# State-space mixer layer followed by shared and routed experts

A Trainium2 kernel in raw Bass, and a series of changes to it. Each change is traced through the code, then its result is given.

The kernel runs a state-space mixer over BATCH = 4 sequences and then shared and routed experts, as five engine programs that are ordered only by the semaphores in `S`. In the mixer, slot `j` of a batch takes in pair `j`, works on pair `j - 1` and finishes pair `j - 2`, with `g = b * PAIRS + j`; most of its buffers have two halves picked by `par`. The routed experts walk ETILES = 160 tiles in groups of DEEP = 4, and each tile uses one of four slots of `ew`, `ew_hi` and `ew_lo`. Operands are split into a high part, mostly made by the scalar engine, and a low part, made by the vector or pool engine. The vector engine first adds `START[name]` once to each listed semaphore, so a wait for `START[name] + k` asks for k increments made by the work itself.

## The inputs

The reference program's inputs, by name, type and shape:

~~~text
L0_attn_input_states: float32 [4, 512, 256]
L0_attn_mask: int32 [1, 1, 256]
L0_attn_W_in: float32 [8512, 256]
L0_attn_conv_w: float32 [4352, 4]
L0_attn_conv_b: float32 [4352]
L0_attn_dt_bias: float32 [64]
L0_attn_A_log: float32 [64]
L0_attn_D: float32 [64]
L0_attn_norm_w: float32 [4096]
L0_attn_W_out: float32 [256, 4096]
L0_ffn_gate_w: float32 [64, 256]
L0_ffn_experts_w1: float32 [64, 176, 256]
L0_ffn_experts_w2: float32 [64, 256, 176]
L0_ffn_shared_gate_up: float32 [704, 256]
L0_ffn_shared_down: float32 [256, 352]
L0_c: float32 [4, 256]
L0_wmod: float32 [256, 1536]
~~~

## The kernel

This version passes the check below. Parts that the changes do not touch are left out, as marked.

~~~python
from contextlib import ExitStack
import numpy as np
import concourse.bass as bass
from concourse import mybir
P = 128
F32 = mybir.dt.float32
F32R = mybir.dt.float32r
U32 = mybir.dt.uint32
ALU = mybir.AluOpType
ACT = mybir.ActivationFunctionType
AX_X = mybir.AxisListType.X
BATCH, SEQ, EMB = 4, 512, 256
HEADS, HEAD_DIM, STATE, TAPS, CHUNK = 64, 64, 128, 4, 32
INTER = HEADS * HEAD_DIM
EXPERTS, EXP_INNER, TOP_K = 64, 176, 6
SHARED_INNER = 2 * EXP_INNER
EPS = 1e-5
TOKENS = BATCH * SEQ
KE = EMB // P
TILES = SEQ // P
PAIRS = INTER // P
CPT = P // CHUNK
SEG = HEADS * CHUNK
SEG_UNIT = 2 * SEQ
UNITS_PER_TILE = SEG // SEG_UNIT
HPU = SEG_UNIT // CHUNK
IN_COLS = 2 * KE * P
NW_AT, D_AT, TAP_AT = 0, 1, 2
SCALARS = TAP_AT + TAPS + 1
W1_COLS = KE * EXP_INNER
IHALF = EXP_INNER // 2
ECOLS = W1_COLS + 2 * EMB
HALVES = 2
BPH = BATCH // HALVES
SH_CHUNKS = -(-SHARED_INNER // P)
UNITS = SH_CHUNKS * BPH
GTILES = TOKENS // P
ETILES = (TOKENS * TOP_K) // P + EXPERTS
EROWS = ETILES * P
DEEP = 4
ZERO_COLS = EROWS * EMB // (BATCH * PAIRS // 2 * P)
TINY = -1.0
def constants():
    k = np.arange(P)
    same = (k[:, None] // CHUNK) == (k[None, :] // CHUNK)
    ident = np.eye(P)
    later = same & (k[:, None] > k[None, :])
    upto = (k[:, None] % CHUNK) <= np.arange(CHUNK)
    return np.concatenate([ident, later, same, upto, (upto - 1.0) * 1e30, np.ones((P, P))], 1).astype(np.float32)
def routing_constants():
    k = np.arange(P)
    return np.concatenate([k[:, None] < k[None, :], (k[:, None] <= k[None, :])[:, :EXPERTS],
                           np.tile(np.arange(ETILES), (P, 1)), np.tile(np.arange(GTILES) * P, (P, 1))], 1).astype(np.float32)
def program(nc, x_t, in_w, out_w, scalars, bc_w, bc_conv, dt_w, dt_bias, a_log, c_t, mod_w, gate_w, shared_w,
            shared_d, expert_w, const, route_const, grouped, outputs, out_t):
    ctx = ExitStack()
    with ctx:
        def sem(name):
            return ctx.enter_context(nc.semaphore(name))
        START = {"wi_lo": 2, "wo_lo": 2, "gate": 2, "y_done": 2, "out_mm": 2, "y_sq": 2, "y_hi": 2, "attn_res": 1,
# ... lines 61 to 65 left out
        def sb(name, shape, dt=F32, on=ctx):
            return on.enter_context(nc.sbuf_tensor(name, shape, dt))
        CONSTS = 4 * P + 2 * CHUNK
# ... lines 69 to 97 left out
        RC = P + EXPERTS + ETILES + GTILES
# ... lines 99 to 203 left out
        bank = [ctx.enter_context(nc.psum_tensor(f"bank{i}", [P, SEQ], F32)) for i in range(8)]
# ... lines 205 to 210 left out
        S = {}
# ... lines 212 to 226 left out
        def tile_pair(a, n, h):
            return a[bass.ds((DEEP * n + 2 * h) * P, 2 * P), :].rearrange("(t p) n -> p t n", p=P)
        def modcol(which, k, b):
            return mod[:, which * KE + k, bass.ds(b, 1)]
        grouped_rows = grouped.rearrange("(r n) -> r n", n=EMB)
        SETUP = 17 * 16
        @block.sync
        def _(sp):
            for dst, src in ((consts[:, :], const), (cvec[:, :, :], c_t), (modw[:, :, :], mod_w),
                             (scal[:, :, :], scalars), (bcw[:, :, :, :], bc_w), (bcc[:, :, :], bc_conv),
                             (dtw[:, :, :], dt_w), (dtb[:, :], dt_bias),
                             (alog[:, :], a_log.partition_broadcast(P)), (gatew[:, :, :], gate_w),
                             (rconst[:, :], route_const), (shw[:, :, :], shared_w), (shd[:, :, :], shared_d)):
                sp.dma_start(dst, src).then_inc(S["setup"], 16)
            for b in range(BATCH):
                x = slice(b * SEQ, (b + 1) * SEQ)
                sp.dma_start(x_all[:, :, x], x_t[:, :, x]).then_inc(S["setup"], 16)
            sp.wait_ge(S["zeros_set"], 1)
            def load_in(b, j, par):
                sp.wait_ge(S["wi_lo"], START["wi_lo"] + b * PAIRS + j - 1)
                sp.dma_start(wi[:, par, :], in_w[bass.ds(j, 1), :, :].rearrange("a p n -> p (a n)"))\
                    .then_inc(S[f"wi{par}"], 16)
            def load_out(b, j, par):
                sp.wait_ge(S["wo_lo"], START["wo_lo"] + b * PAIRS + j - 1)
                sp.dma_start(wo[:, par, :], out_w[bass.ds(j, 1), :, :].rearrange("a p n -> p (a n)"))\
                    .then_inc(S[f"wo{par}"], 16)
            def fill_zeros(b, jj):
                sp.dma_start(grouped.rearrange("(c p n) -> c p n", p=P, n=ZERO_COLS)
                             [bass.ds(b * (PAIRS // 2) + jj, 1), :, :].rearrange("a p n -> p (a n)"), zeros_out[:, :])\
                    .then_inc(S["xs_zero"], 16)
            with sp.Fori(0, BATCH) as b:
                for par in range(2):
                    load_in(b, par, par)
                with sp.Fori(0, PAIRS // 2 - 1) as jj:
                    for par in range(2):
                        load_in(b, 2 * jj + 2 + par, par)
                        load_out(b, 2 * jj + par, par)
                    fill_zeros(b, jj)
                for par in range(2):
                    load_out(b, PAIRS - 2 + par, par)
                fill_zeros(b, PAIRS // 2 - 1)
            def load(n, h):
                i_ = DEEP * n + 2 * h
                owners = [sp.value_load(owner_no[0:1, bass.ds(i_ + c, 1)], min_val=0, max_val=EXPERTS - 1) for c in range(2)]
                for c, e in enumerate(owners):
                    sp.wait_ge(S["w_lo"], START["w_lo"] + i_ + c - 3)
                    sp.wait_ge(S["w2_lo"], START["w2_lo"] + i_ + c - 3)
                    sp.dma_start(ew[:, 2 * h + c, :], expert_w[bass.ds(e, 1), :, :].rearrange("a p n -> p (a n)"))\
                        .then_inc(S[f"w_in{2 * h + c}"], 16)
            def store(n, h):
                sp.wait_ge(S["row_done"], START["row_done"] + DEEP * n + 2 * h + 2)
                sp.dma_start(tile_pair(outputs, n, h), y_rows[:, 2 * h:2 * h + 2, :]).then_inc(S[f"row_out{h}"], 16)
            sp.wait_ge(S["owners"], 1)
            for n in range(2):
                for h in range(2):
                    load(n, h)
            with sp.Fori(1, ETILES // DEEP - 1) as n:
                for h in range(2):
                    store(n - 1, h)
                    load(n + 1, h)
            for n in (ETILES // DEEP - 2, ETILES // DEEP - 1):
                for h in range(2):
                    store(n, h)
            for b in range(BATCH):
                sp.wait_ge(S["final"], START["final"] + (b + 1) * TILES * KE)
                sp.dma_start(out_t[:, :, b * SEQ:(b + 1) * SEQ], x_all[:, :, b * SEQ:(b + 1) * SEQ]).then_inc(S["stored"], 16)
            sp.wait_ge(S["stored"], 16 * BATCH)
        @block.tensor
        def _(pe):
            mm = nc.tensor.matmul
            def split_mm(out, w_hi, w_lo, x_hi, x_lo, first, last):
                mm(out, w_hi, x_hi, start=first, stop=False)
                mm(out, w_hi, x_lo, start=False, stop=False)
                return mm(out, w_lo, x_hi, start=False, stop=last)
            def norm(phase):
                def mean(b):
                    r = phase * BATCH + b
                    if r >= 2:
                        pe.wait_ge(S["centred"], (r - 1) * KE)
                    for k in range(KE):
                        i = mm(p_mean[r % 2][:, :], ones, x_all[:, k, b * SEQ:(b + 1) * SEQ], start=k == 0, stop=k == KE - 1)
                    i.then_inc(S["mean"], 1)
                mean(0)
                for b in range(BATCH):
                    r = phase * BATCH + b
                    if b + 1 < BATCH:
                        mean(b + 1)
                    pe.wait_ge(S["squared"], r + 1)
                    if r >= 2:
                        pe.wait_ge(S["var_eps"], r - 1)
                    for k in range(KE):
                        i = mm(p_var[r % 2][:, :], ones, xsq[:, r % 2, k, :], start=k == 0, stop=k == KE - 1)
                    i.then_inc(S["variance"], 1)
            def slot(b, j, par, do_in=True, do_mid=True, do_out="mid"):
                g = b * PAIRS + j
                x = bass.ds(b * SEQ, SEQ)
                if do_in:
                    pe.wait_ge(S["wi_lo"], START["wi_lo"] + g + 1)
                    pe.wait_ge(S["taps"], START["taps"] + (TAPS - 1) * g)
                    for k in range(KE):
                        w = slice((KE + k) * P, (KE + k + 1) * P)
                        i = split_mm(p_hid[:, :], wi_hi[:, par, w], wi_lo[:, par, w], h_hi[:, k, x], h_lo[:, k, x],
                                     k == 0, k == KE - 1)
                    i.then_inc(S["hid"], 1)
                if do_mid:
                    q = 1 - par
                    pe.wait_ge(S["silu_x"], g)
                    pe.wait_ge(S["xt_done"], START["xt_done"] + g - 1)
                    for t in range(TILES):
                        i = nc.tensor.transpose(p_turn[:, t * P:(t + 1) * P], xf[:, q, t * P:(t + 1) * P], ident)
                    i.then_inc(S["turned"], 1)
                if do_in:
                    pe.wait_ge(S["silu_g"], START["silu_g"] + g)
                    for k in range(KE):
                        w = slice(k * P, (k + 1) * P)
                        i = split_mm(p_gate[:, :], wi_hi[:, par, w], wi_lo[:, par, w], h_hi[:, k, x], h_lo[:, k, x],
                                     k == 0, k == KE - 1)
                    i.then_inc(S["gate"], 1)
                if do_mid:
                    pe.wait_ge(S["xt_done"], START["xt_done"] + g)
                    pe.wait_ge(S["m_done"], g)
                    pe.wait_ge(S["y_skip"], START["y_skip"] + g - 1)
                    for t in range(TILES):
                        for hd in range(2):
                            i = mm(p_y[:, t * P:(t + 1) * P], xt[:, t, hd * HEAD_DIM:hd * HEAD_DIM + P], m[:, t, hd, :],
                                   start=hd == 0, stop=hd == 1)
                    i.then_inc(S["ssm"], 1)
                if do_out:
                    pe.wait_ge(S["y_lo"], g - 1)
                    pe.wait_ge(S["wo_lo"], START["wo_lo"] + g - 1)
                    for k in range(KE):
                        w = slice(k * P, (k + 1) * P)
                        i = split_mm(p_out[k][:, :], wo_hi[:, par, w], wo_lo[:, par, w], y_hi[:, par, :], y_lo[:, par, :],
                                     do_out == "first", do_out == "last")
                    i.then_inc(S["out_mm"], 1)
# ... lines 362 to 371 left out
            with pe.Fori(0, BATCH) as b:
# ... lines 373 to 375 left out
                for p, hi, lo, done in ((p_turn, dtw_hi, dtw_lo, "dt_mm"), (p_hid, bcw_hi[:, 0], bcw_lo[:, 0], "bc_mm"),
                                        (p_gate, bcw_hi[:, 1], bcw_lo[:, 1], "bc_mm")):
                    for k in range(KE):
                        i = split_mm(p[:, :], hi[:, k, :], lo[:, k, :], h_hi[:, k, x], h_lo[:, k, x],
                                     k == 0, k == KE - 1)
                    i.then_inc(S[done], 1)
                pe.wait_ge(S["dt_plus"], b + 1)
                for t in range(TILES):
# ... lines 384 to 390 left out
                with pe.Fori(0, TILES) as t:
                    for n in range(UNITS_PER_TILE):
                        r = (b * TILES + t) * UNITS_PER_TILE + n
                        pe.wait_ge(S["mov_lo"], r + 1)
                        for c in range(2):
# ... lines 396 to 401 left out
                            mm(bank[4 * n + c][:, :], ident_r, mask_r[:, None, :].broadcast_to([P, HPU // 2, CHUNK]),
                               start=False, stop=True).then_inc(S["seg_mm"], 1)
                            mm(bank[4 * n + 2 + c][:, :], same_r, hi, start=True, stop=False)
                            mm(bank[4 * n + 2 + c][:, :], same_r, lo, start=False, stop=False)
# ... lines 406 to 420 left out
                slot(b, PAIRS + 1, 1, do_in=False, do_mid=False, do_out="last")
                pe.wait_ge(S["ssq_done"], START["ssq_done"] + (b + 1) * PAIRS)
                mm(p_hid[:, :], ones, ssq[:, :], start=True, stop=True).then_inc(S["ssq_mm"], 1)
            pe.wait_ge(S["attn_res"], START["attn_res"] + BATCH * KE)
            norm(1)
# ... lines 426 to 456 left out
            mm(p_offset[0:EXPERTS, EXPERTS:EXPERTS + 8], upto_e[0:EXPERTS, :], tiles_row[0:EXPERTS, 0:8],
               start=True, stop=True).then_inc(S["offset_mm"], 1)
            pe.wait_ge(S["passed"], 1)
            mm(p_owner[:, 0:ETILES], ones[0:EXPERTS, :], passed[0:EXPERTS, :], start=True, stop=True)\
# ... lines 461 to 464 left out
            def down(u, w_hi, w_lo, rows, q, first=False, last=False):
                hi, lo = hw_hi[0:rows, q, :], hw_lo[0:rows, q, :]
                pe.wait_ge(S["hw_hi"], START["hw_hi"] + u + 1)
                for k in range(KE):
                    w = slice(k * P, (k + 1) * P)
                    mm(p_moe[q * KE + k][:, :], w_hi[0:rows, w], hi, start=first, stop=False)
                    mm(p_moe[q * KE + k][:, :], w_lo[0:rows, w], hi, start=False, stop=False)
                pe.wait_ge(S["weighted"], START["weighted"] + u + 1)
                for k in range(KE):
                    i = mm(p_moe[q * KE + k][:, :], w_hi[0:rows, k * P:(k + 1) * P], lo, start=False, stop=last)
                i.then_inc(S["expert_mm"], 1)
            with pe.Fori(0, HALVES) as hf:
                base = hf * UNITS
                pe.wait_ge(S["result"], START["result"] + hf * BPH * KE)
                def shared_rows(n):
                    return min(P, SHARED_INNER - n * P)
                def inner_shared(u):
                    n, q = divmod(u, BPH)
                    rows = shared_rows(n)
                    pe.wait_ge(S["weighted"], START["weighted"] + base + u - 1)
                    x = bass.ds((hf * BPH + q) * SEQ, SEQ)
                    for p, at_ in ((p_inner[q], 0), (p_comb[q], SHARED_INNER)):
                        for k in range(KE):
                            w = slice(at_ + n * P, at_ + n * P + rows)
                            i = split_mm(p[0:rows, :], shw_hi[:, k, w], shw_lo[:, k, w], h_hi[:, k, x], h_lo[:, k, x],
                                         k == 0, k == KE - 1)
                    i.then_inc(S["inner"], 1)
                def down_shared(u):
                    n, q = divmod(u, BPH)
                    down(base + u, shd_hi[:, n, :], shd_lo[:, n, :], shared_rows(n), q, first=n == 0, last=n == SH_CHUNKS - 1)
                SU = SH_CHUNKS * BPH
# ... lines 496 to 500 left out
            def turn(n, r):
                i_ = DEEP * n + r
                pe.wait_ge(S[f"x_in{r // 2}"], 16 * n + 16)
                pe.wait_ge(S["x_lo"], START["x_lo"] + i_ - 1)
                for k in range(KE):
                    i = nc.tensor.transpose(p_x[r % 2][:, k * P:(k + 1) * P], x_rows[:, r, k * P:(k + 1) * P], ident)
                i.then_inc(S["x_turned"], 1)
            def first(n, r):
                i_ = DEEP * n + r
                pe.wait_ge(S["w_lo"], START["w_lo"] + i_ + 1)
                pe.wait_ge(S["hid_silu"], START["hid_silu"] + i_ - 1)
                pe.wait_ge(S["x_lo"], START["x_lo"] + i_ + 1)
                for a in range(2):
                    for k in range(KE):
                        w = slice(k * EXP_INNER + a * IHALF, k * EXP_INNER + (a + 1) * IHALF)
                        x = slice(k * P, (k + 1) * P)
                        i = split_mm(p_first[r % 2][0:IHALF, a * P:(a + 1) * P], ew_hi[:, r, w], ew_lo[:, r, w],
                                     xe_hi[:, r, x], xe_lo[:, r, x], k == 0, k == KE - 1)
                i.then_inc(S["first_mm"], 1)
            def second(n, r):
                i_ = DEEP * n + r
                pe.wait_ge(S["row_done"], START["row_done"] + i_ - 1)
                pe.wait_ge(S["w2_lo"], START["w2_lo"] + i_ + 1)
                pe.wait_ge(S["hid_lo"], START["hid_lo"] + i_ + 1)
                for a in range(2):
                    w = slice(W1_COLS + a * EMB, W1_COLS + (a + 1) * EMB)
                    x = slice(a * P, (a + 1) * P)
                    i = split_mm(p_row[r % 2][:, 0:EMB], hid_hi[0:IHALF, r % 2, x], hid_lo[0:IHALF, r % 2, x],
                                 ew_hi[0:IHALF, r, w], ew_lo[0:IHALF, r, w], a == 0, a == 1)
                i.then_inc(S["second_mm"], 1)
            def step(n, r, before_it=True, ahead=True):
                if ahead:
                    turn(n + (r + 2) // DEEP, (r + 2) % DEEP)
                first(n, r)
                if before_it:
                    second(n - 1 if r == 0 else n, (r - 1) % DEEP)
# ... lines 537 to 557 left out
        def _(act):
            f = nc.scalar.activation
            def high(dst, src):
                return f(dst, src, ACT.Identity)
            act.wait_ge(S["setup"], SETUP)
            f(cact[:, :, :], cvec[:, :, :], ACT.Silu).then_inc(S["silu_c"], 1)
            f(consts_r[:, :], consts[:, 0:3 * P + 2 * CHUNK], ACT.Identity).then_inc(S["consts_cast"], 1)
            for dst, src in ((dtw_hi, dtw), (bcw_hi, bcw), (gatew_hi, gatew)):
                high(dst[:], src[:]).then_inc(S["setup_hi"], 1)
            f(aexp[:, :], alog[:, :], ACT.Exp).then_inc(S["aneg_exp"], 1)
            def norm(phase):
                def square(b):
                    r = phase * BATCH + b
                    act.wait_ge(S["centred"], (r + 1) * KE)
                    if r >= 2:
                        act.wait_ge(S["variance"], r - 1)
                    f(xsq[:, r % 2], xc[:, r % 2], ACT.Square).then_inc(S["squared"], 1)
                square(0)
                for b in range(BATCH):
# ... lines 577 to 591 left out
            def take_in(b, j, par):
                g = b * PAIRS + j
                act.wait_ge(S[f"wi{par}"], 8 * (g - par) + 16)
                act.wait_ge(S["gate"], START["gate"] + g - 1)
                high(wi_hi[:, par, :], wi[:, par, :]).then_inc(S["wi_hi"], 1)
            def slot(b, j, par, do_in=True, next_in=True, take_out=True, finish=True):
                g = b * PAIRS + j
                if finish:
                    act.wait_ge(S["y_done"], START["y_done"] + g - 1)
                    act.wait_ge(S["out_mm"], START["out_mm"] + g - 3)
                    f(y_hi[:, par, :], y[:, par, :], ACT.Identity, scale=scal[:, bass.ds(j - 2, 1), NW_AT:NW_AT + 1]
                      .rearrange("p a n -> p (a n)")).then_inc(S["y_hi"], 1)
                if do_in:
                    def col(at_):
                        return scal[:, bass.ds(j, 1), at_:at_ + 1].rearrange("p a n -> p (a n)")
                    act.wait_ge(S["hid"], g + 1)
                    f(acc[:, par, :], p_hid[:, :], ACT.Identity, bias=col(TAP_AT + TAPS),
                      scale=col(TAP_AT + TAPS - 1)).then_inc(S["tap0"], 1)
                if finish:
                    act.wait_ge(S["ssq_done"], START["ssq_done"] + g - 2)
                    f(ysq[:, :], y[:, par, :], ACT.Square).then_inc(S["y_sq"], 1)
                if next_in:
                    take_in(b, j + 1, 1 - par)
                if do_in:
                    act.wait_ge(S["gate"], START["gate"] + g + 1)
                    f(gs[:, par, :], p_gate[:, :], ACT.Silu).then_inc(S["silu_g"], 1)
                    act.wait_ge(S["taps"], START["taps"] + (TAPS - 1) * (g + 1))
                    f(xf[:, par, :], acc[:, par, :], ACT.Silu).then_inc(S["silu_x"], 1)
                if take_out:
                    q = 1 - par
                    act.wait_ge(S[f"wo{q}"], 8 * (g - 1 - q) + 16)
                    act.wait_ge(S["out_mm"], START["out_mm"] + g - 2)
                    high(wo_hi[:, q, :], wo[:, q, :]).then_inc(S["wo_hi"], 1)
            act.wait_ge(S["mod_chain"], 10)
            norm(0)
            with act.Fori(0, BATCH) as b:
# ... lines 628 to 631 left out
                for n, p in enumerate((p_hid, p_gate)):
                    act.wait_ge(S["bc_mm"], 2 * b + n + 1)
                    f(bcacc[:, n, :], p[:, :], ACT.Identity, bias=bcc[:, n, TAPS:TAPS + 1],
                      scale=bcc[:, n, TAPS - 1:TAPS]).then_inc(S["bc_tap0"], 1)
                act.wait_ge(S["at_done"], b + 1)
                high(at_hi[:, :, :], at[:, :, :]).then_inc(S["at_split_hi"], 1)
                act.wait_ge(S["bc_taps"], 2 * (TAPS - 1) * (b + 1))
                for n in range(2):
                    f(bcf[:, n, :], bcacc[:, n, :], ACT.Silu).then_inc(S["bc_silu"], 1)
# ... lines 641 to 666 left out
            for dst, src in ((shw_hi, shw), (shd_hi, shd)):
                high(dst[:], src[:]).then_inc(S["setup_hi"], 1)
            for b in range(BATCH):
                act.wait_ge(S["lsub_done"], b + 1)
# ... lines 671 to 676 left out
            def unit(u, q, rows=P):
                act.wait_ge(S["inner"], u + 1)
                act.wait_ge(S["weighted"], START["weighted"] + u - 1)
                f(hs[0:rows, q, :], p_inner[q][0:rows, :], ACT.Silu).then_inc(S["inner_silu"], 1)
                act.wait_ge(S["prod"], u + 1)
                act.wait_ge(S["expert_mm"], START["expert_mm"] + u - 1)
                high(hw_hi[0:rows, q, :], hw[0:rows, q, :]).then_inc(S["hw_hi"], 1)
            with act.Fori(0, HALVES) as hf:
                for u in range(UNITS):
                    unit(hf * UNITS + u, u % BPH, min(P, SHARED_INNER - u // BPH * P))
            def weights(n, r):
                i_ = DEEP * n + r
                act.wait_ge(S[f"w_in{r}"], 16 * n + 16)
                act.wait_ge(S["second_mm"], START["second_mm"] + i_ - 3)
                high(ew_hi[:, r, :], ew[:, r, :]).then_inc(S["w_hi"], 1)
            def rows_in(n, r):
                i_ = DEEP * n + r
                act.wait_ge(S["x_turned"], START["x_turned"] + i_ + 1)
                act.wait_ge(S["first_mm"], START["first_mm"] + i_ - 3)
                high(xe_hi[:, r, :], p_x[r % 2][:, 0:EMB]).then_inc(S["x_hi"], 1)
            def step(n, r, ahead1=True, ahead=True):
                i_ = DEEP * n + r
                if ahead1:
                    weights(n + (r + 1) // DEEP, (r + 1) % DEEP)
                if ahead:
                    rows_in(n + (r + 2) // DEEP, (r + 2) % DEEP)
                act.wait_ge(S["hid_lo"], START["hid_lo"] + i_ - 1)
                act.wait_ge(S["first_mm"], START["first_mm"] + i_ + 1)
                f(hid[0:IHALF, r % 2, :], p_first[r % 2][0:IHALF, 0:2 * P], ACT.Silu).then_inc(S["hid_silu"], 1)
                act.wait_ge(S["second_mm"], START["second_mm"] + i_ - 1)
                act.wait_ge(S["hid_silu"], START["hid_silu"] + i_ + 1)
                high(hid_hi[0:IHALF, r % 2, :], hid[0:IHALF, r % 2, :]).then_inc(S["hid_hi"], 1)
            weights(0, 0)
            rows_in(0, 0)
            rows_in(0, 1)
            with act.Fori(0, ETILES // DEEP - 1) as n:
                for r in range(DEEP):
                    step(n, r)
            for r in range(DEEP):
                step(ETILES // DEEP - 1, r, ahead1=r < DEEP - 1, ahead=r < DEEP - 2)
        @block.vector
        def _(dve):
            v = nc.vector
            def low(dst, src, hi):
                return v.tensor_tensor(dst, src, hi.bitcast(F32), ALU.subtract)
            for n, (name, credit) in enumerate(START.items()):
                v.memset(start[:, n:n + 1], 0.0).then_inc(S[name], credit)
            v.memset(zeros_out[:, :], 0.0).then_inc(S["zeros_set"], 1)
            dve.wait_ge(S["setup"], SETUP)
            dve.wait_ge(S["setup_hi"], 3)
            for dst, src, hi in ((dtw_lo, dtw, dtw_hi), (bcw_lo, bcw, bcw_hi), (gatew_lo, gatew, gatew_hi)):
                low(dst[:], src[:], hi[:]).then_inc(S["setup_lo"], 1)
            dve.wait_ge(S["mod_mm"], 1)
            v.tensor_copy(mod[:, :, :], p_out[0][:, 0:6 * KE * BATCH].rearrange("p (n b) -> p n b", b=BATCH))\
# ... lines 731 to 746 left out
            v.tensor_scalar(gmag[:, :], gmag[:, :], 0.25, None, ALU.max).then_inc(S["mod_chain"], 1)
            v.tensor_scalar(gsign[:, :], gsign[:, :], -1.0, None, ALU.add).then_inc(S["mod_chain"], 1)
            dve.wait_ge(S["mod_chain"], 7)
            for n, w in enumerate((2, 5)):
# ... lines 751 to 755 left out
                def centre(b):
                    r = phase * BATCH + b
                    dve.wait_ge(S["mean"], r + 1)
                    if r >= 2:
                        dve.wait_ge(S["normed"], (r - 1) * KE)
                        dve.wait_ge(S["squared"], r - 1)
                    for k in range(KE):
                        v.scalar_tensor_tensor(xc[:, r % 2, k, :], p_mean[r % 2][:, :], -1.0 / EMB,
                                               x_all[:, k, b * SEQ:(b + 1) * SEQ], ALU.mult, ALU.add)\
                            .then_inc(S["centred"], 1)
# ... lines 766 to 779 left out
                    dve.wait_ge(S["rstd_done"], r + 1)
                    dve.wait_ge(S["squared"], r + 1)
                    v.tensor_tensor(xc[:, r % 2], xc[:, r % 2], rstd[:, r % 2, None, :].broadcast_to([P, KE, SEQ]),
                                    ALU.mult).then_inc(S["xhat"], 1)
                for b in (BATCH - 2, BATCH - 1):
                    split(b, phase)
            def split(b, phase):
                r = phase * BATCH + b
                dve.wait_ge(S["normed_hi"], (r + 1) * KE)
                for k in range(KE):
                    x = slice(b * SEQ, (b + 1) * SEQ)
                    low(h_lo[:, k, x], h[:, r % 2, k, :], h_hi[:, k, x]).then_inc(S["normed_lo"], 1)
            def tap(d, dst, src, taps, done, base):
                if d > 1:
                    dve.wait_ge(S[done], START.get(done, 0) + base + d - 1)
                v.scalar_tensor_tensor(dst[:, d:], src[:, 0:SEQ - d], taps(TAPS - 1 - d), dst[:, d:],
                                       ALU.mult, ALU.add).then_inc(S[done], 1)
            def conv(dst, src, taps, done, base):
                for d in range(1, TAPS):
                    tap(d, dst, src, taps, done, base)
            def moving(b, t, n):
                r = (b * TILES + t) * UNITS_PER_TILE + n
                dve.wait_ge(S["seg_mm"], START["seg_mm"] + 4 * (r - 1))
                a = at[:, :, :].rearrange("p t h -> p (t h)")[:, bass.ds(t * HEADS + n * HPU, HPU)]
                v.tensor_tensor(mov_hi[:, n, :].rearrange("p (h l) -> p h l", l=CHUNK),
                                a[:, :, None].broadcast_to([P, HPU, CHUNK]),
                                upto[:, None, :].broadcast_to([P, HPU, CHUNK]), ALU.mult).then_inc(S["mov_hi"], 1)
            def segments(b, t, n):
                r = (b * TILES + t) * UNITS_PER_TILE + n
                dve.wait_ge(S["seg_exp"], START["seg_exp"] + 4 * (r + 1))
                J = PAIRS // UNITS_PER_TILE
                out = el[:, n * J:(n + 1) * J, bass.ds(t, 1), :, :].rearrange("p j a h l -> p j (a h l)")
                v.tensor_tensor(out, e1[:, n, :].rearrange("p (j n) -> p j n", j=J),
                                e2[:, n, :].rearrange("p (j n) -> p j n", j=J), ALU.add).then_inc(S["seg_done"], 1)
            def slot(b, j, par, do_in=True, do_mid=True, finish=True):
                g = b * PAIRS + j
                q = 1 - par
                def col(pair, at_):
                    return scal[:, bass.ds(pair, 1), at_:at_ + 1].rearrange("p a n -> p (a n)")
                if do_mid:
                    dve.wait_ge(S["ssm"], START["ssm"] + g - 1)
                    e = el[:, bass.ds(j - 1, 1), :, :, :].rearrange("p a t h l -> p (a t h) l")
                    v.tensor_tensor(m[:, :, :, :].rearrange("p t h (r l) -> p (t h) r l", l=CHUNK),
                                    e[:, :, None, :].broadcast_to([P, TILES * 2, CPT, CHUNK]),
                                    gmask[:, :, :, :].rearrange("p t h (r l) -> p (t h) r l", l=CHUNK), ALU.mult)\
                        .then_inc(S["m_done"], 1)
                    dve.wait_ge(S["turned"], g)
                    d = dt[:, :, bass.ds(2 * (j - 1), 2)]
                    v.tensor_tensor(xt[:, :, :].rearrange("p t (a n) -> p t a n", a=3)[:, :, 0:3:2, :],
                                    p_turn[:, :].rearrange("p (t a n) -> p t a n", t=TILES, a=2),
                                    d[:, :, :, None].broadcast_to([P, TILES, 2, HEAD_DIM]), ALU.mult)\
                        .then_inc(S["xt_done"], 1)
                if do_in:
                    dve.wait_ge(S["tap0"], g + 1)
                    tap(1, acc[:, par, :], p_hid, lambda n: col(j, TAP_AT + n), "taps", (TAPS - 1) * g)
                if finish:
                    dve.wait_ge(S["y_hi"], START["y_hi"] + g - 1)
                    dve.wait_ge(S["out_mm"], START["out_mm"] + g - 3)
                    v.scalar_tensor_tensor(y_lo[:, par, :], y[:, par, :], col(j - 2, NW_AT), y_hi[:, par, :].bitcast(F32),
                                           ALU.mult, ALU.subtract).then_inc(S["y_lo"], 1)
                if do_in:
                    for d in range(2, TAPS):
                        tap(d, acc[:, par, :], p_hid, lambda n: col(j, TAP_AT + n), "taps", (TAPS - 1) * g)
                if do_mid:
                    dve.wait_ge(S["ssm"], START["ssm"] + g)
                    v.scalar_tensor_tensor(yt[:, :], xf[:, q, :], col(j - 1, D_AT), p_y[:, :], ALU.mult, ALU.add)\
                        .then_inc(S["y_skip"], 1)
                    dve.wait_ge(S["y_skip"], START["y_skip"] + g)
                    dve.wait_ge(S["y_sq"], START["y_sq"] + g - 2)
                    v.tensor_tensor(y[:, q, :], yt[:, :], gs[:, q, :], ALU.mult).then_inc(S["y_done"], 1)
            norm(0)
            v.memset(xt[:, :, :], 0.0).then_inc(S["aneg_done"], 1)
            with dve.Fori(0, BATCH) as b:
                dve.wait_ge(S["dt_mm"], b + 1)
                v.tensor_scalar(z[:, :], p_turn[:, :], dtb[:, 0:1], None, ALU.add).then_inc(S["z_done"], 1)
                dve.wait_ge(S["z_done"], 2 * b + 1)
                v.scalar_tensor_tensor(zabs[:, :], z[:, :], -1.0, z[:, :], ALU.mult, ALU.max).then_inc(S["z_done"], 1)
# ... lines 857 to 890 left out
                dve.wait_ge(S["ssq_mm"], START["ssq_mm"] + b + 1)
                v.tensor_scalar(ms, p_hid[:, :], 1.0 / INTER, EPS, ALU.mult, ALU.add).then_inc(S["ssq_var"], 1)
                dve.wait_ge(S["ssq_std"], b + 1)
                v.reciprocal(rinv, rms).then_inc(S["ssq_inv"], 1)
# ... lines 895 to 908 left out
            for dst, src, hi in ((shw_lo, shw, shw_hi), (shd_lo, shd, shd_hi)):
                low(dst[:], src[:], hi[:]).then_inc(S["setup_lo"], 1)
            chain = [0]
            def step(i):
                i.then_inc(S["router_chain"], 1)
                chain[0] = chain[0] + 1
                dve.wait_ge(S["router_chain"], chain[0])
            def wide(a):
                return a[:, :, None].broadcast_to([P, TILES, EXPERTS])
# ... lines 918 to 940 left out
            def link(i):
                i.then_inc(S["route_chain"], 1)
                route[0] = route[0] + 1
                dve.wait_ge(S["route_chain"], route[0])
# ... lines 945 to 963 left out
            link(i)
            v.tensor_scalar(rows6[:, :, :], key8[:, :, 0:TOP_K], -1.0, None, ALU.add).then_inc(S["rows_done"], 1)
            dve.wait_ge(S["owner_mm"], 1)
            v.tensor_scalar(owner_no[:, :], p_owner[:, 0:ETILES], float(EXPERTS - 1), None, ALU.min).then_inc(S["owners"], 1)
            def unit(u, q, rows=P):
                dve.wait_ge(S["inner_silu"], u + 1)
                dve.wait_ge(S["hw_hi"], START["hw_hi"] + u - 1)
                v.tensor_tensor(hw[0:rows, q, :], hs[0:rows, q, :], p_comb[q][0:rows, :], ALU.mult)\
                    .then_inc(S["prod"], 1)
                dve.wait_ge(S["hw_hi"], START["hw_hi"] + u + 1)
                dve.wait_ge(S["expert_mm"], START["expert_mm"] + u - 1)
                low(hw_lo[0:rows, q, :], hw[0:rows, q, :], hw_hi[0:rows, q, :]).then_inc(S["weighted"], 1)
# ... lines 976 to 985 left out
            for k in range(TOP_K):
# ... lines 987 to 992 left out
                dve.wait_ge(S["share_chain"], 3 * k + 2)
                v.tensor_reduce(share6[:, :, k], same_key[:, :, :], AX_X, ALU.add).then_inc(S["share_chain"], 1)
            def rows_in(n, r):
                dve.wait_ge(S["x_hi"], DEEP * n + r + 1)
                low(xe_lo[:, r, :], p_x[r % 2][:, 0:EMB], xe_hi[:, r, :]).then_inc(S["x_lo"], 1)
            def second_weights(n, r):
                dve.wait_ge(S["w_hi"], DEEP * n + r + 1)
                w = slice(W1_COLS, ECOLS)
                low(ew_lo[:, r, w], ew[:, r, w], ew_hi[:, r, w]).then_inc(S["w2_lo"], 1)
            def row_out(n, r):
                i_ = DEEP * n + r
                dve.wait_ge(S["second_mm"], START["second_mm"] + i_ + 1)
                dve.wait_ge(S[f"row_out{r // 2}"], START["row_out0"] + 16 * n)
                v.tensor_copy(y_rows[:, r, :], p_row[r % 2][:, 0:EMB]).then_inc(S["row_done"], 1)
            def step(n, r, before_it=True, ahead=True, ahead2=True):
                if ahead2:
                    rows_in(n + (r + 2) // DEEP, (r + 2) % DEEP)
                dve.wait_ge(S["hid_hi"], DEEP * n + r + 1)
                low(hid_lo[0:IHALF, r % 2, :], hid[0:IHALF, r % 2, :], hid_hi[0:IHALF, r % 2, :]).then_inc(S["hid_lo"], 1)
                if ahead:
                    second_weights(n + (r + 1) // DEEP, (r + 1) % DEEP)
                if before_it:
                    row_out(n - 1 if r == 0 else n, (r - 1) % DEEP)
# ... lines 1016 to 1027 left out
            with dve.Fori(0, BATCH) as b:
                for t in range(TILES):
# ... lines 1030 to 1037 left out
                    for k in range(1, TOP_K):
                        dve.wait_ge(S["acc_chain"], done + k)
                        v.scalar_tensor_tensor(a, got[:, t % 2, k, :], share_of[:, bass.ds(g * TOP_K + k, 1)], a,
                                               ALU.mult, ALU.add).then_inc(S["acc_chain"], 1)
                    dve.wait_ge(S["acc_turned"], START["acc_turned"] + g + 1)
                    for k in range(KE):
# ... lines 1044 to 1047 left out
        def _(pool):
            g_ = nc.gpsimd
            def low(dst, src, hi):
                return g_.tensor_tensor(dst, src, hi.bitcast(F32), ALU.subtract)
            def take_in(b, j, par):
                g = b * PAIRS + j
                pool.wait_ge(S["wi_hi"], g + 1)
                low(wi_lo[:, par, :], wi[:, par, :], wi_hi[:, par, :]).then_inc(S["wi_lo"], 1)
            def slot(b, j, par, next_in=True, take_out=True, finish=True):
                g = b * PAIRS + j
                if finish:
                    pool.wait_ge(S["y_sq"], START["y_sq"] + g - 1)
                    pool.wait_ge(S["ssq_done"], START["ssq_done"] + g - 2)
                    pool.wait_ge(S["ssq_zero"], b + 1)
                    g_.tensor_tensor(ssq[:, :], ssq[:, :], ysq[:, :], ALU.add).then_inc(S["ssq_done"], 1)
                if next_in:
                    take_in(b, j + 1, 1 - par)
                if take_out:
                    pool.wait_ge(S["wo_hi"], g)
                    low(wo_lo[:, 1 - par, :], wo[:, 1 - par, :], wo_hi[:, 1 - par, :]).then_inc(S["wo_lo"], 1)
            pool.wait_ge(S["normed_lo"], BATCH * KE)
            g_.memset(zero[:, :], 0.0).then_inc(S["zero_set"], 1)
# ... lines 1070 to 1072 left out
            with pool.Fori(0, BATCH) as b:
                pool.wait_ge(S["ssq_mm"], START["ssq_mm"] + b)
                zeros = zero[:, :].broadcast_to([P, SEQ])
                g_.tensor_tensor(ssq[:, :], zeros, zeros, ALU.add).then_inc(S["ssq_zero"], 1)
                with pool.Fori(0, TILES) as t:
                    for n in range(UNITS_PER_TILE):
# ... lines 1079 to 1096 left out
            def pass_by():
                return g_.tensor_tensor(passing[:, :], no[:, 0:1], no[:, 0:1], ALU.add)
            def row_numbers(g, par):
                g_.tensor_tensor(row_at[:, par, :], rows6[:, :, :].rearrange("p t k -> p (t k)")[:, bass.ds(g * TOP_K, TOP_K)],
                                 no[:, 0:TOP_K], ALU.add).then_inc(S["row_at"], 1)
            pool.wait_ge(S["h_copied"], BATCH)
            pool.wait_ge(S["xs_zero"], 16 * BATCH * PAIRS // 2)
            pool.wait_ge(S["rows_done"], 1)
            def send(g, use, par):
# ... lines 1106 to 1121 left out
            def load_rows(n, h):
                pool.wait_ge(S["x_turned"], START["x_turned"] + DEEP * n + 2 * h - 2)
                pool.dma_start(x_rows[:, 2 * h:2 * h + 2, :], tile_pair(grouped_rows, n, h)).then_inc(S[f"x_in{h}"], 16)
            def take(n, r, more=True):
                pool.wait_ge(S["w_hi"], DEEP * n + r + 1)
                w = slice(0, W1_COLS)
                low(ew_lo[:, r, w], ew[:, r, w], ew_hi[:, r, w]).then_inc(S["w_lo"], 1)
                if more and r % 2 == 0:
                    load_rows(n + 1, r // 2)
# ... lines 1131 to 1137 left out
            for r in range(DEEP):
                take(ETILES // DEEP - 1, r, more=False)
            pool.wait_ge(S["row_out0"], START["row_out0"] + 16 * ETILES // DEEP)
            pool.wait_ge(S["row_out1"], START["row_out1"] + 16 * ETILES // DEEP)
            with pool.Fori(0, BATCH) as b:
# ... lines 1143 to 1152 left out
def kernel(L0_attn_input_states, L0_attn_mask, L0_attn_W_in, L0_attn_conv_w, L0_attn_conv_b, L0_attn_dt_bias,
# ... lines 1154 to 1157 left out
    def rows(a):
        return a.reshape(-1, P, a.shape[1]).transpose(1, 0, 2)
# ... lines 1160 to 1194 left out
    args = [nc.dram_tensor(n, a.shape, F32, kind="ExternalInput").ap() for n, a in arrays.items()]
    out = nc.dram_tensor("out_t", (P, KE, TOKENS), F32, kind="ExternalOutput").ap()
    grouped = nc.dram_tensor("grouped", (EROWS * EMB,), F32).ap()
    outputs = nc.dram_tensor("outputs", (EROWS, EMB), F32).ap()
# ... lines 1199 to 1202 left out
~~~

## The check

Each version is built for the chip and then run in the instruction-level simulator with its race detector on. The run must end, and the outputs must be finite and agree with the reference within bounds. A version can fail by a data race (a PSUM bank conflict among them), a semaphore race, a deadlock, NaN or inf, wrong values, a read of memory that it has not written, or a refusal by the build. The simulator fills memory that was never written with NaN and refuses most reads of bytes that still belong to an earlier tile.

## Change 1, to the kernel above

~~~diff
--- before.py
+++ after.py
@@ -242,29 +242,19 @@
                 x = slice(b * SEQ, (b + 1) * SEQ)
                 sp.dma_start(x_all[:, :, x], x_t[:, :, x]).then_inc(S["setup"], 16)
             sp.wait_ge(S["zeros_set"], 1)
-            def load_in(b, j, par):
-                sp.wait_ge(S["wi_lo"], START["wi_lo"] + b * PAIRS + j - 1)
-                sp.dma_start(wi[:, par, :], in_w[bass.ds(j, 1), :, :].rearrange("a p n -> p (a n)"))\
-                    .then_inc(S[f"wi{par}"], 16)
-            def load_out(b, j, par):
-                sp.wait_ge(S["wo_lo"], START["wo_lo"] + b * PAIRS + j - 1)
-                sp.dma_start(wo[:, par, :], out_w[bass.ds(j, 1), :, :].rearrange("a p n -> p (a n)"))\
-                    .then_inc(S[f"wo{par}"], 16)
-            def fill_zeros(b, jj):
-                sp.dma_start(grouped.rearrange("(c p n) -> c p n", p=P, n=ZERO_COLS)
-                             [bass.ds(b * (PAIRS // 2) + jj, 1), :, :].rearrange("a p n -> p (a n)"), zeros_out[:, :])\
-                    .then_inc(S["xs_zero"], 16)
             with sp.Fori(0, BATCH) as b:
-                for par in range(2):
-                    load_in(b, par, par)
-                with sp.Fori(0, PAIRS // 2 - 1) as jj:
+                with sp.Fori(0, PAIRS // 2) as jj:
+                    sp.dma_start(grouped.rearrange("(c p n) -> c p n", p=P, n=ZERO_COLS)
+                                 [bass.ds(b * (PAIRS // 2) + jj, 1), :, :].rearrange("a p n -> p (a n)"), zeros_out[:, :])\
+                        .then_inc(S["xs_zero"], 16)
                     for par in range(2):
-                        load_in(b, 2 * jj + 2 + par, par)
-                        load_out(b, 2 * jj + par, par)
-                    fill_zeros(b, jj)
-                for par in range(2):
-                    load_out(b, PAIRS - 2 + par, par)
-                fill_zeros(b, PAIRS // 2 - 1)
+                        g = b * PAIRS + 2 * jj + par
+                        sp.wait_ge(S["wi_lo"], START["wi_lo"] + g - 1)
+                        sp.dma_start(wi[:, par, :], in_w[bass.ds(2 * jj + par, 1), :, :].rearrange("a p n -> p (a n)"))\
+                            .then_inc(S[f"wi{par}"], 16)
+                        sp.wait_ge(S["wo_lo"], START["wo_lo"] + g - 1)
+                        sp.dma_start(wo[:, par, :], out_w[bass.ds(2 * jj + par, 1), :, :].rearrange("a p n -> p (a n)"))\
+                            .then_inc(S[f"wo{par}"], 16)
             def load(n, h):
                 i_ = DEEP * n + 2 * h
                 owners = [sp.value_load(owner_no[0:1, bass.ds(i_ + c, 1)], min_val=0, max_val=EXPERTS - 1) for c in range(2)]
~~~

The sync engine's separate `load_in`, `load_out` and `fill_zeros` helpers become one loop over `jj` that issues a zero fill, then for each `par` the `wi` load and the `wo` load of the same pair. Two things are to be checked: whether every `wo_lo` wait can be met by pairs whose `wi` loads were issued before it, and whether each `wi_lo` wait still protects `wi[:, par, :]` from early overwriting.

The wait ahead of the `wo` load of pair g asks for `START["wo_lo"] + g - 1`, which is the splits of pairs 0 to g - 2. The pool engine splits pair g - 2 in slot g - 1, where `take_in(b, j + 1, 1 - par)` stands ahead of that split and waits for `wi_hi` at g + 1, so pair g's `wi` must be loaded. The new loop issues exactly that `wi` load before the `wo_lo` wait. The `wi` load itself waits for `wi_lo` of pair g - 2, made in pool slot g - 3, and every load of pairs up to g - 1 has been issued by then. Each wait rests on loads already issued.

`wi[:, par, :]` is read by the scalar engine's `high` and then by the pool's `low`, which waits for that `wi_hi`. The `wi_lo` increment thus follows both reads. PAIRS is 32, so pairs g and g - 2 share a half, and `START["wi_lo"] + g - 1` includes pair g - 2. `wi{par}` still gains 16 per pair, which `8 * (g - par) + 16` counts, and the fills still number 4 * 16 = 64.

Verdict: it passes the check.

Result: the version passed the check.

## Change 2, on top of change 1

~~~diff
--- before.py
+++ after.py
@@ -310,14 +310,6 @@
             def slot(b, j, par, do_in=True, do_mid=True, do_out="mid"):
                 g = b * PAIRS + j
                 x = bass.ds(b * SEQ, SEQ)
-                if do_in:
-                    pe.wait_ge(S["wi_lo"], START["wi_lo"] + g + 1)
-                    pe.wait_ge(S["taps"], START["taps"] + (TAPS - 1) * g)
-                    for k in range(KE):
-                        w = slice((KE + k) * P, (KE + k + 1) * P)
-                        i = split_mm(p_hid[:, :], wi_hi[:, par, w], wi_lo[:, par, w], h_hi[:, k, x], h_lo[:, k, x],
-                                     k == 0, k == KE - 1)
-                    i.then_inc(S["hid"], 1)
                 if do_mid:
                     q = 1 - par
                     pe.wait_ge(S["silu_x"], g)
@@ -326,6 +318,13 @@
                         i = nc.tensor.transpose(p_turn[:, t * P:(t + 1) * P], xf[:, q, t * P:(t + 1) * P], ident)
                     i.then_inc(S["turned"], 1)
                 if do_in:
+                    pe.wait_ge(S["wi_lo"], START["wi_lo"] + g + 1)
+                    pe.wait_ge(S["taps"], START["taps"] + (TAPS - 1) * g)
+                    for k in range(KE):
+                        w = slice((KE + k) * P, (KE + k + 1) * P)
+                        i = split_mm(p_hid[:, :], wi_hi[:, par, w], wi_lo[:, par, w], h_hi[:, k, x], h_lo[:, k, x],
+                                     k == 0, k == KE - 1)
+                    i.then_inc(S["hid"], 1)
                     pe.wait_ge(S["silu_g"], START["silu_g"] + g)
                     for k in range(KE):
                         w = slice(k * P, (k + 1) * P)
@@ -684,11 +683,10 @@
                 act.wait_ge(S["x_turned"], START["x_turned"] + i_ + 1)
                 act.wait_ge(S["first_mm"], START["first_mm"] + i_ - 3)
                 high(xe_hi[:, r, :], p_x[r % 2][:, 0:EMB]).then_inc(S["x_hi"], 1)
-            def step(n, r, ahead1=True, ahead=True):
+            def step(n, r, ahead=True):
                 i_ = DEEP * n + r
-                if ahead1:
-                    weights(n + (r + 1) // DEEP, (r + 1) % DEEP)
                 if ahead:
+                    weights(n + (r + 2) // DEEP, (r + 2) % DEEP)
                     rows_in(n + (r + 2) // DEEP, (r + 2) % DEEP)
                 act.wait_ge(S["hid_lo"], START["hid_lo"] + i_ - 1)
                 act.wait_ge(S["first_mm"], START["first_mm"] + i_ + 1)
@@ -697,13 +695,14 @@
                 act.wait_ge(S["hid_silu"], START["hid_silu"] + i_ + 1)
                 high(hid_hi[0:IHALF, r % 2, :], hid[0:IHALF, r % 2, :]).then_inc(S["hid_hi"], 1)
             weights(0, 0)
+            weights(0, 1)
             rows_in(0, 0)
             rows_in(0, 1)
             with act.Fori(0, ETILES // DEEP - 1) as n:
                 for r in range(DEEP):
                     step(n, r)
             for r in range(DEEP):
-                step(ETILES // DEEP - 1, r, ahead1=r < DEEP - 1, ahead=r < DEEP - 2)
+                step(ETILES // DEEP - 1, r, ahead=r < DEEP - 2)
         @block.vector
         def _(dve):
             v = nc.vector
@@ -779,14 +778,12 @@
                 for k in range(KE):
                     x = slice(b * SEQ, (b + 1) * SEQ)
                     low(h_lo[:, k, x], h[:, r % 2, k, :], h_hi[:, k, x]).then_inc(S["normed_lo"], 1)
-            def tap(d, dst, src, taps, done, base):
-                if d > 1:
-                    dve.wait_ge(S[done], START.get(done, 0) + base + d - 1)
-                v.scalar_tensor_tensor(dst[:, d:], src[:, 0:SEQ - d], taps(TAPS - 1 - d), dst[:, d:],
-                                       ALU.mult, ALU.add).then_inc(S[done], 1)
             def conv(dst, src, taps, done, base):
                 for d in range(1, TAPS):
-                    tap(d, dst, src, taps, done, base)
+                    if d > 1:
+                        dve.wait_ge(S[done], START.get(done, 0) + base + d - 1)
+                    v.scalar_tensor_tensor(dst[:, d:], src[:, 0:SEQ - d], taps(TAPS - 1 - d), dst[:, d:],
+                                           ALU.mult, ALU.add).then_inc(S[done], 1)
             def moving(b, t, n):
                 r = (b * TILES + t) * UNITS_PER_TILE + n
                 dve.wait_ge(S["seg_mm"], START["seg_mm"] + 4 * (r - 1))
@@ -819,17 +816,14 @@
                                     p_turn[:, :].rearrange("p (t a n) -> p t a n", t=TILES, a=2),
                                     d[:, :, :, None].broadcast_to([P, TILES, 2, HEAD_DIM]), ALU.mult)\
                         .then_inc(S["xt_done"], 1)
-                if do_in:
-                    dve.wait_ge(S["tap0"], g + 1)
-                    tap(1, acc[:, par, :], p_hid, lambda n: col(j, TAP_AT + n), "taps", (TAPS - 1) * g)
                 if finish:
                     dve.wait_ge(S["y_hi"], START["y_hi"] + g - 1)
                     dve.wait_ge(S["out_mm"], START["out_mm"] + g - 3)
                     v.scalar_tensor_tensor(y_lo[:, par, :], y[:, par, :], col(j - 2, NW_AT), y_hi[:, par, :].bitcast(F32),
                                            ALU.mult, ALU.subtract).then_inc(S["y_lo"], 1)
                 if do_in:
-                    for d in range(2, TAPS):
-                        tap(d, acc[:, par, :], p_hid, lambda n: col(j, TAP_AT + n), "taps", (TAPS - 1) * g)
+                    dve.wait_ge(S["tap0"], g + 1)
+                    conv(acc[:, par, :], p_hid, lambda n: col(j, TAP_AT + n), "taps", (TAPS - 1) * g)
                 if do_mid:
                     dve.wait_ge(S["ssm"], START["ssm"] + g)
                     v.scalar_tensor_tensor(yt[:, :], xf[:, q, :], col(j - 1, D_AT), p_y[:, :], ALU.mult, ALU.add)\
~~~

The `hid` matmuls move behind the `p_turn` transposes, the vector engine runs all taps together after `y_lo`, and the scalar engine calls `weights` two tiles ahead instead of one. Two things are to be checked: whether the `second_mm` wait in `weights` can be met and protects `ew_hi[:, r, :]` at that distance, and whether the reordered `slot` waits on `turned`, `hid` and `tap0` form no cycle.

In tile i's `step`, `weights` now serves tile i + 2 and waits for `START["second_mm"] + i - 1`, the second matmuls of tiles 0 to i - 2. Its slot last held tile i - 2. `first` waits for that tile's `w_lo` and `second` for its `w2_lo`, and the Trainium skill ("TensorE: Matmul & The Clock Gate") states that matmuls complete in program order, so the count follows every read. `second` of tile i - 2 needs `hid_hi` from scalar step i - 2; ahead of it, `first` of tile i - 1 needs `w_hi` and `x_hi` from step i - 3. None of this waits on step i. Two opening calls and 158 steps give 160 tiles.

In slot g the transposes wait for `silu_x` and `xt_done` of slot g - 1, so `turned` comes without `hid`. `y_hi` stands ahead of the scalar engine's `hid` wait and needs slot g - 1's `y_done`, so `y_lo` runs. `hid` follows `turned`, `tap0` follows `hid`, and the taps follow `tap0`. `ssm` needs `m_done` and `xt_done`, both made ahead of the `tap0` wait. The chain has no circle.

Verdict: it passes the check.

Result: the version passed the check.

## Change 3, to the kernel above

~~~diff
--- before.py
+++ after.py
@@ -320,14 +320,6 @@
             def slot(b, j, par, do_in=True, do_mid=True, do_out="mid"):
                 g = b * PAIRS + j
                 x = bass.ds(b * SEQ, SEQ)
-                if do_in:
-                    pe.wait_ge(S["wi_lo"], START["wi_lo"] + g + 1)
-                    pe.wait_ge(S["taps"], START["taps"] + (TAPS - 1) * g)
-                    for k in range(KE):
-                        w = slice((KE + k) * P, (KE + k + 1) * P)
-                        i = split_mm(p_hid[:, :], wi_hi[:, par, w], wi_lo[:, par, w], h_hi[:, k, x], h_lo[:, k, x],
-                                     k == 0, k == KE - 1)
-                    i.then_inc(S["hid"], 1)
                 if do_mid:
                     q = 1 - par
                     pe.wait_ge(S["silu_x"], g)
@@ -336,6 +328,13 @@
                         i = nc.tensor.transpose(p_turn[:, t * P:(t + 1) * P], xf[:, q, t * P:(t + 1) * P], ident)
                     i.then_inc(S["turned"], 1)
                 if do_in:
+                    pe.wait_ge(S["wi_lo"], START["wi_lo"] + g + 1)
+                    pe.wait_ge(S["taps"], START["taps"] + (TAPS - 1) * g)
+                    for k in range(KE):
+                        w = slice((KE + k) * P, (KE + k + 1) * P)
+                        i = split_mm(p_hid[:, :], wi_hi[:, par, w], wi_lo[:, par, w], h_hi[:, k, x], h_lo[:, k, x],
+                                     k == 0, k == KE - 1)
+                    i.then_inc(S["hid"], 1)
                     pe.wait_ge(S["silu_g"], START["silu_g"] + g)
                     for k in range(KE):
                         w = slice(k * P, (k + 1) * P)
@@ -601,15 +600,14 @@
                     act.wait_ge(S["out_mm"], START["out_mm"] + g - 3)
                     f(y_hi[:, par, :], y[:, par, :], ACT.Identity, scale=scal[:, bass.ds(j - 2, 1), NW_AT:NW_AT + 1]
                       .rearrange("p a n -> p (a n)")).then_inc(S["y_hi"], 1)
+                    act.wait_ge(S["ssq_done"], START["ssq_done"] + g - 2)
+                    f(ysq[:, :], y[:, par, :], ACT.Square).then_inc(S["y_sq"], 1)
                 if do_in:
                     def col(at_):
                         return scal[:, bass.ds(j, 1), at_:at_ + 1].rearrange("p a n -> p (a n)")
                     act.wait_ge(S["hid"], g + 1)
                     f(acc[:, par, :], p_hid[:, :], ACT.Identity, bias=col(TAP_AT + TAPS),
                       scale=col(TAP_AT + TAPS - 1)).then_inc(S["tap0"], 1)
-                if finish:
-                    act.wait_ge(S["ssq_done"], START["ssq_done"] + g - 2)
-                    f(ysq[:, :], y[:, par, :], ACT.Square).then_inc(S["y_sq"], 1)
                 if next_in:
                     take_in(b, j + 1, 1 - par)
                 if do_in:
@@ -789,14 +787,12 @@
                 for k in range(KE):
                     x = slice(b * SEQ, (b + 1) * SEQ)
                     low(h_lo[:, k, x], h[:, r % 2, k, :], h_hi[:, k, x]).then_inc(S["normed_lo"], 1)
-            def tap(d, dst, src, taps, done, base):
-                if d > 1:
-                    dve.wait_ge(S[done], START.get(done, 0) + base + d - 1)
-                v.scalar_tensor_tensor(dst[:, d:], src[:, 0:SEQ - d], taps(TAPS - 1 - d), dst[:, d:],
-                                       ALU.mult, ALU.add).then_inc(S[done], 1)
             def conv(dst, src, taps, done, base):
                 for d in range(1, TAPS):
-                    tap(d, dst, src, taps, done, base)
+                    if d > 1:
+                        dve.wait_ge(S[done], START.get(done, 0) + base + d - 1)
+                    v.scalar_tensor_tensor(dst[:, d:], src[:, 0:SEQ - d], taps(TAPS - 1 - d), dst[:, d:],
+                                           ALU.mult, ALU.add).then_inc(S[done], 1)
             def moving(b, t, n):
                 r = (b * TILES + t) * UNITS_PER_TILE + n
                 dve.wait_ge(S["seg_mm"], START["seg_mm"] + 4 * (r - 1))
@@ -829,17 +825,14 @@
                                     p_turn[:, :].rearrange("p (t a n) -> p t a n", t=TILES, a=2),
                                     d[:, :, :, None].broadcast_to([P, TILES, 2, HEAD_DIM]), ALU.mult)\
                         .then_inc(S["xt_done"], 1)
-                if do_in:
-                    dve.wait_ge(S["tap0"], g + 1)
-                    tap(1, acc[:, par, :], p_hid, lambda n: col(j, TAP_AT + n), "taps", (TAPS - 1) * g)
                 if finish:
                     dve.wait_ge(S["y_hi"], START["y_hi"] + g - 1)
                     dve.wait_ge(S["out_mm"], START["out_mm"] + g - 3)
                     v.scalar_tensor_tensor(y_lo[:, par, :], y[:, par, :], col(j - 2, NW_AT), y_hi[:, par, :].bitcast(F32),
                                            ALU.mult, ALU.subtract).then_inc(S["y_lo"], 1)
                 if do_in:
-                    for d in range(2, TAPS):
-                        tap(d, acc[:, par, :], p_hid, lambda n: col(j, TAP_AT + n), "taps", (TAPS - 1) * g)
+                    dve.wait_ge(S["tap0"], g + 1)
+                    conv(acc[:, par, :], p_hid, lambda n: col(j, TAP_AT + n), "taps", (TAPS - 1) * g)
                 if do_mid:
                     dve.wait_ge(S["ssm"], START["ssm"] + g)
                     v.scalar_tensor_tensor(yt[:, :], xf[:, q, :], col(j - 1, D_AT), p_y[:, :], ALU.mult, ALU.add)\
~~~

The `hid` matmuls move behind the `p_turn` transposes, the scalar engine's `ysq` square moves ahead of the `tap0` activation, and the vector engine runs all taps together after `y_lo`. Two things are to be checked: whether the `ssq_done` wait, now ahead of `tap0`, depends only on work already able to finish, and whether `turned`, `hid` and `tap0` are awaited across the `slot` functions without a cycle.

In slot g the scalar engine waits for `START["ssq_done"] + g - 2`, the pool's adds of pairs 0 to g - 3. The pool adds pair g - 3 at the head of slot g - 1, ahead of `take_in`, once `y_sq` shows that pair's square from scalar slot g - 1. To get there it needs `wi_hi` at g and `wo_hi` at g - 2 in its slot g - 2, and the scalar engine made both in its own slot g - 2. No step of this needs `tap0` of slot g. The square still stands behind the `y_done` wait and still adds 1 per pair.

The transposes of slot g wait for `silu_x` at g and `START["xt_done"] + g - 1`, both from slot g - 1. The vector engine's `turned` wait is thus met without `hid`. Its `y_lo` needs `y_hi`, which the scalar engine issues ahead of its `hid` wait. `hid` needs `wi_lo` of pair g and the `3 * g` taps of earlier pairs, then releases `tap0`, which releases `conv`. The vector engine's `ssm` wait behind `conv` needs `m_done` and `xt_done`, made ahead of the `tap0` wait. Every arrow points forward.

Verdict: it passes the check.

Result: the version passed the check.

## Change 4, on top of change 2

~~~diff
--- before.py
+++ after.py
@@ -590,15 +590,14 @@
                     act.wait_ge(S["out_mm"], START["out_mm"] + g - 3)
                     f(y_hi[:, par, :], y[:, par, :], ACT.Identity, scale=scal[:, bass.ds(j - 2, 1), NW_AT:NW_AT + 1]
                       .rearrange("p a n -> p (a n)")).then_inc(S["y_hi"], 1)
+                    act.wait_ge(S["ssq_done"], START["ssq_done"] + g - 2)
+                    f(ysq[:, :], y[:, par, :], ACT.Square).then_inc(S["y_sq"], 1)
                 if do_in:
                     def col(at_):
                         return scal[:, bass.ds(j, 1), at_:at_ + 1].rearrange("p a n -> p (a n)")
                     act.wait_ge(S["hid"], g + 1)
                     f(acc[:, par, :], p_hid[:, :], ACT.Identity, bias=col(TAP_AT + TAPS),
                       scale=col(TAP_AT + TAPS - 1)).then_inc(S["tap0"], 1)
-                if finish:
-                    act.wait_ge(S["ssq_done"], START["ssq_done"] + g - 2)
-                    f(ysq[:, :], y[:, par, :], ACT.Square).then_inc(S["y_sq"], 1)
                 if next_in:
                     take_in(b, j + 1, 1 - par)
                 if do_in:
@@ -683,10 +682,11 @@
                 act.wait_ge(S["x_turned"], START["x_turned"] + i_ + 1)
                 act.wait_ge(S["first_mm"], START["first_mm"] + i_ - 3)
                 high(xe_hi[:, r, :], p_x[r % 2][:, 0:EMB]).then_inc(S["x_hi"], 1)
-            def step(n, r, ahead=True):
+            def step(n, r, ahead1=True, ahead=True):
                 i_ = DEEP * n + r
+                if ahead1:
+                    weights(n + (r + 1) // DEEP, (r + 1) % DEEP)
                 if ahead:
-                    weights(n + (r + 2) // DEEP, (r + 2) % DEEP)
                     rows_in(n + (r + 2) // DEEP, (r + 2) % DEEP)
                 act.wait_ge(S["hid_lo"], START["hid_lo"] + i_ - 1)
                 act.wait_ge(S["first_mm"], START["first_mm"] + i_ + 1)
@@ -695,14 +695,13 @@
                 act.wait_ge(S["hid_silu"], START["hid_silu"] + i_ + 1)
                 high(hid_hi[0:IHALF, r % 2, :], hid[0:IHALF, r % 2, :]).then_inc(S["hid_hi"], 1)
             weights(0, 0)
-            weights(0, 1)
             rows_in(0, 0)
             rows_in(0, 1)
             with act.Fori(0, ETILES // DEEP - 1) as n:
                 for r in range(DEEP):
                     step(n, r)
             for r in range(DEEP):
-                step(ETILES // DEEP - 1, r, ahead=r < DEEP - 2)
+                step(ETILES // DEEP - 1, r, ahead1=r < DEEP - 1, ahead=r < DEEP - 2)
         @block.vector
         def _(dve):
             v = nc.vector
~~~

The scalar engine's `ysq` square moves ahead of the `tap0` activation, and `weights` returns to one tile ahead, governed by `ahead1`, with only `weights(0, 0)` before the loop. Two things are to be checked: whether the `ssq_done` wait ahead of `tap0` can be met by work not behind that activation, and whether `weights` runs exactly once per tile, in the order that `w_hi` counts.

The `ssq_done` wait in slot g asks for `START["ssq_done"] + g - 2`, so the newest add is that of pair g - 3. The pool makes it as the first work of slot g - 1, waiting for `START["y_sq"] + g - 2`, the square which the scalar engine issued in slot g - 1. Pool slot g - 2 ahead of it needs `wi_hi` at g and `wo_hi` at g - 2, both from scalar slot g - 2. `hid` and `tap0` of slot g appear nowhere in this chain, so the square can go ahead of them. That same count keeps `ysq` from being overwritten before the pool has read it.

`weights(0, 0)` makes `w_hi` 1. Tile i's `step` then serves tile i + 1: i = 0 to 155 in the loop gives tiles 1 to 156, and `ahead1=r < DEEP - 1` gives 157, 158 and 159. That is 160 calls in tile order, so `w_hi` at `DEEP * n + r + 1` stands for the tile read. The call waits for `START["second_mm"] + i - 2`, which includes tile i - 3, the slot's last user, and `second` of tile i - 3 follows `w_lo` and `w2_lo` of it.

Verdict: it passes the check.

Result: the version passed the check.

## Change 5, to the kernel above

~~~diff
--- before.py
+++ after.py
@@ -601,6 +601,8 @@
                     act.wait_ge(S["out_mm"], START["out_mm"] + g - 3)
                     f(y_hi[:, par, :], y[:, par, :], ACT.Identity, scale=scal[:, bass.ds(j - 2, 1), NW_AT:NW_AT + 1]
                       .rearrange("p a n -> p (a n)")).then_inc(S["y_hi"], 1)
+                    act.wait_ge(S["ssq_done"], START["ssq_done"] + g - 2)
+                    f(ysq[:, :], y[:, par, :], ACT.Square).then_inc(S["y_sq"], 1)
                 if do_in:
                     def col(at_):
                         return scal[:, bass.ds(j, 1), at_:at_ + 1].rearrange("p a n -> p (a n)")
~~~

The scalar engine's `slot` gains a `ysq` square with its `ssq_done` wait and `y_sq` increment ahead of the `tap0` activation, while the existing one behind it stays. Two things are to be checked: whether the `y_sq` counts awaited by the vector and pool engines still name the pair they mean, and whether every write of `ysq` is ordered against the pool engine's read of it into `ssq`.

Each square adds 1 to `y_sq`, and a `slot` with `finish` now runs two. The pool waits in slot g for `START["y_sq"] + g - 1` and the vector engine for `START["y_sq"] + g - 2`, which count one square per pair. After slot 2, which finishes pair 0, the count is `START["y_sq"] + 2`, the value that the pool takes in slot 3 for pair 1. The counts name the wrong pair.

`ysq[:, :]` is a single buffer and both squares write all of it. Both wait for the same `START["ssq_done"] + g - 2`, the adds of pairs up to g - 3; neither asks for the add of pair g - 2. Between them stand only the `hid` wait and `tap0`, and the `hid` matmuls wait for `wi_lo` and `taps`, not for `y_sq`.

In slot 2 the first square brings `y_sq` to `START["y_sq"] + 1`, which releases the pool's read of `ysq`, and the second square's wait is already met. Its write is ordered after neither the first write nor that read: a data race on `ysq`. The surplus count is this write's own increment, so the miscount acts only after it.

Verdict: it fails with a data race.

Result: the version failed with a data race.

~~~text
RaceCondition: Single-core race (core 0)
WRITE(ysq) without proper synchronization with prior op WRITE(ysq) which is Activation instruction #81, but this WRITE is only synchronized with Activation instructions through #76.
Prior Instruction I-2200 : ACT Activation wait:S[ssq_done]>=R[Activation_tmp_2187] out=[dt.float32@ysq_set:[[512, 128], [1, 512]]] in=[dt.float32@e2_set+1024:[[2048, 128], [1, 512]], 0, 1, 0] func=ActivationFunctionType.Square  update:S[y_sq]++1
Current Instruction I-2218 : ACT Activation wait:S[ssq_done]>=R[Activation_tmp_2187] out=[dt.float32@ysq_set:[[512, 128], [1, 512]]] in=[dt.float32@e2_set+1024:[[2048, 128], [1, 512]], 0, 1, 0] func=ActivationFunctionType.Square  update:S[y_sq]++1
~~~
